# A change to a kernel

A Trainium2 kernel in raw Bass. Each change is traced through the code before it is run; then its result is given, and at the end why.

## The inputs

From the reference program:

~~~python
kernel_name = 'mk_conv_attn_hybrid_d4_conv_nhwc128_r2_65a61b'
~~~

The reference program's inputs, by name, type and shape:

~~~text
x: float32 [2, 32, 32, 64]
L0_conv_w_in: float32 [256, 64]
L0_conv_conv_w: float32 [128, 1, 3, 3]
L0_conv_conv_b: float32 [128]
L0_conv_x_proj_w: float32 [4, 40, 128]
L0_conv_dt_w: float32 [4, 128, 8]
L0_conv_dt_b: float32 [4, 128]
L0_conv_A_logs: float32 [512, 16]
L0_conv_Ds: float32 [512]
L0_conv_ln_w: float32 [128]
L0_conv_ln_b: float32 [128]
L0_conv_w_out: float32 [64, 128]
L1_conv_Wf: float32 [64, 64]
L1_conv_bf: float32 [64]
L1_conv_Wi: float32 [64, 64]
L1_conv_bi: float32 [64]
L1_conv_Wd: float32 [64, 64]
L1_conv_bd: float32 [64]
L1_conv_A_real: float32 [32, 7, 7]
L1_conv_A_imag: float32 [32, 7, 7]
L1_conv_B_real: float32 [32, 7, 7]
L1_conv_B_imag: float32 [32, 7, 7]
L2_attn_w_in: float32 [384, 64]
L2_attn_w_out: float32 [64, 128]
L2_attn_b_out: float32 [64]
L2_attn_ln_w: float32 [64]
L2_ffn_router_w: float32 [64, 8]
L2_ffn_router_b: float32 [8]
L2_ffn_expert_w: float32 [8, 64, 64]
L2_ffn_expert_b: float32 [8, 64]
L3_attn_v_matrix: float32 [4, 8, 1, 64, 64]
L3_attn_q_matrix: float32 [4, 8, 1, 64, 64]
L3_ffn_sigma: float32 [16]
L3_ffn_phi: float32 [2048, 16]
L3_ffn_M_u: float32 [4, 3, 64, 64]
L3_ffn_M_phi_plus: float32 [4, 16, 64, 64]
L3_ffn_M_phi_minus: float32 [4, 16, 64, 64]
L3_ffn_log_weights: float32 [4]
L3_ffn_gumbel: float32 [4]
~~~

## The kernel

This version passes the check below. Parts that the changes do not touch are left out, as marked.

~~~python
from contextlib import ExitStack
import numpy as np
import concourse.bass as bass
from concourse import mybir
F32 = mybir.dt.float32
F32R = mybir.dt.float32r
ALU = mybir.AluOpType
ACT = mybir.ActivationFunctionType
AX = mybir.AxisListType
ADD, SUB, MUL, MAX, MIN = ALU.add, ALU.subtract, ALU.mult, ALU.max, ALU.min
P = 128
B, H, W, C = 2, 32, 32, 64
L = H * W
HALF = L // 2
DI, NS, RANK = 128, 16, 8
DIRS = (1, 2, 3, 0)
ND = len(DIRS)
BLOCKS = ND * B
UNITS = BLOCKS * NS
# ... lines 20 to 26 left out
LAYERS, LH = 4, 8
KF = 16
# ... lines 29 to 34 left out
for _name, _n in (("ident", P), ("pair", P), ("pick", NS), ("low", 1), ("mean", P), ("center", P),
                  ("heads", P), ("split", P), ("merge", 4 * P), ("rank", E), ("sign", 1)):
# ... lines 37 to 40 left out
V_CONVB, V_D, V_LNW, V_LNB, V_BF, V_BI, V_BD, V_BOUT, NVEC = 0, 1, 5, 6, 7, 9, 11, 13, 14
# ... lines 42 to 51 left out
def wait(engine, sem, value):
    if isinstance(value, int) and value <= 0:
        return
    engine.wait_ge(sem, value)
def program(nc, x_cm, consts, vec, rows, w_in, conv_w, w_dt, w_bc, par, w_out, w_gate, ab, dft,
            w_qv, w_k, w_attn, w_router, w_expert, b_expert, v_t, q_t, phi, sigma, m_phi, m_u, out):
    with ExitStack() as ctx:
# ... lines 59 to 61 left out
        def sig(name):
            if name not in sems:
                sems[name] = ctx.enter_context(nc.semaphore(name))
            return sems[name]
# ... lines 66 to 76 left out
        ps = ctx.enter_context(nc.psum_tensor("ps", [P, 8, HALF], F32))
        def banks(a, n=2):
            return ps[:, a:a + n, :].rearrange("p a n -> p (a n)")
# ... lines 80 to 88 left out
        ident = con("ident")
        sel = sb("sel", [P, NS, P], F32R)
        PAD, FRONT, STACKED = 34 * 34, 22 * DI, 2 * HALF
        stack = sb("stack", [P, max(B * PAD + FRONT + STACKED, 8 * TOE)], F32R)
# ... lines 93 to 99 stand in the diff
        def take(n):
            a = cut[0]
            cut[0] += n
            assert cut[0] <= AREA, cut
            return area[:, a:a + n]
        xc = take(B * L).rearrange("p (b n) -> p b n", b=B)
        delta = take(2 * L).rearrange("p (s n) -> p s n", s=2)
        u_in = take(2 * L).rearrange("p (s n) -> p s n", s=2)
# ... lines 108 to 113 stand in the diff
        dft_sb = take(2 * L).rearrange("p (r n) -> p r n", r=2)
        ab_sb = take(P)[0:2 * KK].rearrange("p (f m) -> p f m", f=2)
        w_z = take(ND * P).rearrange("p (k m) -> p k m", k=ND)
        rows_high = take(HALF)
        w_rows = take(ND * 64).rearrange("p (k a m) -> p k a m", k=ND, a=2)
        spec = take(2 * L).rearrange("p (r n) -> p r n", r=4)
        ai2, bi2 = (take(L).rearrange("p (r n) -> p r n", r=2) for _ in range(2))
        size2, rstd = take(L), take(L)
        scaled_out = c_sb[:, 0, :]
        x_norm = prod[:, 0, :]
        mags, scales = y_first, squares
        rows_raw, rows_mask = tok[:, 0:4, :].rearrange("p j n -> p (j n)"), tok[:, 4:8, :].rearrange("p j n -> p (j n)")
        high = lambda t: t.bitcast(F32R)
        def c_raw(n):
            return rows_raw if n else y_first[:, 0:HALF]
        w_dt_sb = c_sb[0:RANK, 0, :].rearrange("p (a k m) -> p a k m", a=2, k=ND)
        w_front = state[:, 0:2, :].rearrange("p s n -> p (s n)")[:, 0:11 * DI]
        w_taps, w_in_sb = w_front[:, 0:9 * DI], w_front[:, 9 * DI:]
        convw_b = state[:, 2:4, :].rearrange("p s n -> p (s n)")[:, 0:9 * DI]
        cut[0] = 0
        xn1, sp_f, sp_i, sp_r, sp_a, sp_x, sp_d, sp_o, sp_v, sp_m, sp_n, sp_s = (take(L) for _ in range(12))
        cut[0] = 0
# ... lines 136 to 143 left out
        cut[0] = 0
        v_tok, q_e, q_t_sb, k_e, k_tok = (take(2 * L) for _ in range(5))
        cut[0] = tail
# ... lines 147 to 155 left out
        cut[0] = KF * TOE + 4 * L
# ... lines 157 to 163 left out
        cut[0] = later
# ... lines 165 to 168 left out
        cut[0] = tail
        fin = ln_c
        z_gate = sb("z_gate", [P, B, L])
        u_t = z_gate[:].rearrange("p b n -> p (b n)")[:, 0:2 * (HALF + 1)].rearrange("p (t n) -> p t n", t=2)
        w_gate_sb = sb("w_gate_sb", [P, 3, 2, 64])
        par_sb = sb("par_sb", [P, ND, 17])
        floors = sb("floors", [P, ND, NS])
# ... lines 176 to 183 left out
        front_hl = spare[:, B * PAD:B * PAD + FRONT].rearrange("p (s n) -> p s n", s=2)
        b_rows = spare[0:64, B * PAD + FRONT:B * PAD + FRONT + STACKED].rearrange("p (s n) -> p s n", s=2)
        xn_hl = sel[:].rearrange("p i m -> p (i m)").rearrange("p (s n) -> p s n", s=2)
        toep_hl = [t.rearrange("p (a s n) -> p a s n", a=2, s=2) for t in (
# ... lines 188 to 194 stand in the diff
                count[0] += 1
                ins.then_inc(sem, 1)
                if hold:
                    engine.wait_ge(sem, count[0])
            return link
        def block_of(u):
            n, i = divmod(u, NS)
            b, k = divmod(n, ND)
            return n, b, k, i
        def half(ap, h):
            return ap[:, h * HALF:(h + 1) * HALF]
        def c_landed(engine, u):
            engine.wait_ge(sig(f"c_in_{u % COPIES}"), 16 * (u // COPIES + 1))
        def scan_order(t, k):
            if k == 3:
                return t
            if k == 1:
                return t[:, ::-1]
            turned = t.rearrange("p (h w) -> p w h", h=H)
            return turned if k == 0 else turned[:, ::-1, ::-1]
        def part(view, k, h):
            return half(view, h) if k % 2 else view[:, 16 * h:16 * h + 16, :]
        def lines(t, k):
            return t if k % 2 else t.rearrange("p (w h) -> p w h", w=W)
# ... lines 219 to 239 stand in the diff
            return t[:, 0:HALF], t[:, HALF:L]
        tau, det = halves(sp_d)
        tau2, det2 = halves(sp_o)
        gap, lam2 = halves(sp_x)
# ... lines 244 to 251 left out
        def recurrence(dve, link):
# ... lines 253 to 255 left out
            def both(t):
                return t.unsqueeze(1).broadcast_to([P, 2, HALF])
# ... lines 258 to 319 left out
        def norm_dve(dve, link, n, src, dst):
            for u in range(UN):
                ins = dve.bn_stats(bn[:, u, :], units(src)[:, u, :])
# ... lines 323 to 330 left out
            dve.tensor_tensor(units(dst), units(ln_c), over(st_rstd, C), MUL).then_inc(sig("normed"), 1)
        def norm_act(act, link, n):
            act.wait_ge(sig("norm_var"), n)
            link(act.activation(st_rstd, st_var, ACT.Ln, bias=eps5[:], scale=1.0 / C))
            act.activation(st_rstd, st_rstd, ACT.Exp, scale=-0.5).then_inc(sig("norm_rstd"), 1)
        def filtered(engine, p, g):
            s, t = divmod(g, 2)
            wait(engine, sig("convolved"), 4 * p + g + 1)
            if g == 0:
                wait(engine, sig("mixed"), 2 * p)
            b = 0 if engine is nc.scalar else 1
            dst = filt[64 * s:64 * s + 64, :, b, t * HALF:(t + 1) * HALF].rearrange("p a (y n) -> p y a n", y=2)
            src = ps[64 * b:64 * b + 64, 2 + 2 * (g % 2):4 + 2 * (g % 2), :].rearrange("p y (a n) -> p y a n", a=2)
            if b == 0:
                engine.activation(dst, src, ACT.Copy).then_inc(sig("filtered_0"), 1)
            else:
                engine.tensor_copy(dst, src).then_inc(sig("filtered_1"), 1)
# ... lines 348 to 358 left out
        def copy_g(engine, l, copy, src):
# ... lines 360 to 363 left out
            for row in range(2):
                at = slice(64 * row, 64 * row + 64)
                copy(g_two[at, b, at], src[own, own], *extra)
            copy(g_sb[own, own], src[own, own], *extra).then_inc(sig(f"g_ready_{b}"), 1)
        def back(engine):
            engine.wait_ge(sig("mixed"), KF)
            h = 0 if engine is nc.scalar else 1
            dst = y_back[:, h * HALF:(h + 1) * HALF].rearrange("p (g n) -> p g n", n=P)[:, :, ::-1]
            src = ps[:, h, :].rearrange("p (g n) -> p g n", n=P)
            if h == 0:
                engine.activation(dst, src, ACT.Copy).then_inc(sig("back_0"), 1)
            else:
                engine.tensor_copy(dst, src).then_inc(sig("back_1"), 1)
        block = ctx.enter_context(nc.Block())
        @block.sync
        def _(sp):
            def load(name, dst, src):
                sp.dma_start(dst, src).then_inc(sig(name), 16)
# ... lines 382 to 384 left out
            load("conv_w_in", convw_b, conv_w.broadcast_to([P, 9 * DI]))
# ... lines 386 to 390 left out
            load("rows_in", rowb[:], rows.broadcast_to([P, NROW]))
# ... lines 392 to 396 left out
            load("out_gate_in", dft_sb[0:2 * KK, :, :], dft)
            sp.wait_ge(*after("phi_scaled"))
            sp.dma_start(phi_dram.ap(), phi_sb).then_inc(sig("phi_out"), 16)
# ... lines 400 to 419 stand in the diff
            load("linear_weights_in", v_sb, v_t)
            load("linear_weights_in", q_sb, q_t)
            sp.wait_ge(sig("dve_recurred"), 1)
# ... lines 423 to 428 left out
            sp.wait_ge(sig("m_added"), 4)
            load("ar_in", ar_in, m_u)
            sp.wait_ge(*after("attn_done"))
            sp.wait_ge(sig("phi_out"), 16)
            for odd, cols in ((0, HALF), (1, HALF + 1)):
                src = bass.AP(phi_dram, 640 * odd + 1 - odd, [[1, P], [2 * 640, KF], [1, cols]])
                sp.dma_start(toep[:, :, odd * HALF:odd * HALF + cols], src).then_inc(sig("toep_in"), 16)
            for h in range(2):
                sp.wait_ge(sig("out_ready"), h + 1)
                sp.dma_start(out[:, h * HALF:(h + 1) * HALF], fin[:, h * HALF:(h + 1) * HALF]).then_inc(sig("stored"), 16)
            sp.wait_ge(sig("stored"), 32)
        @block.gpsimd
        def _(pool):
# ... lines 442 to 448 left out
            pool.tensor_tensor(w_taps.rearrange("p (t d) -> p t d", t=9), w_in_sb[:, 0:DI].unsqueeze(1).broadcast_to([P, 9, DI]),
                               convw_b.rearrange("p (t d) -> p t d", t=9), MUL).then_inc(reach("taps_ready"), 1)
            pool.wait_ge(sig("pair_in"), 16)
            pool.tensor_copy(sel[:], con("pick").unsqueeze(2).broadcast_to([P, NS, P])).then_inc(reach("sel_ready"), 1)
# ... lines 453 to 457 left out
            def weigh(u):
                pool.wait_ge(sig("scanned"), u + 1)
                c_landed(pool, u)
                wait(pool, sig("summed"), u - PRODS + 1)
# ... lines 462 to 495 stand in the diff
            for u in range(UNITS - 1):
# ... lines 497 to 522 stand in the diff
                    signed(bi2, 3)
                elif (n, i) == (4, 14):
                    pool.wait_ge(sig("y_copied"), 1)
                    pool.tensor_tensor(y_first, y_first, z_gate[:, 0, :], MUL).then_inc(sig("first_gated"), 1)
            for n, u in enumerate(range(1, UN, 2)):
# ... lines 528 to 554 left out
        def _(act):
# ... lines 556 to 560 left out
            act.activation(small[:, 5:6], small[:, 4:5], ACT.Exp, scale=-0.5).then_inc(sig("gn_rstd"), 1)
            act.wait_ge(sig("gn_out"), 1)
            for b in range(B):
                own = slice(64 * b, 64 * b + 64)
                act.activation(pads[b][own, 1:33, 1:33], x_norm[own].rearrange("p (h w) -> p h w", h=H),
                               ACT.Copy).then_inc(sig("x_high"), 1)
            act.wait_ge(*after("taps_ready"))
            act.activation(front_hl[:, 0, :], w_front, ACT.Copy).then_inc(sig("front_high"), 1)
            act.wait_ge(sig("w_dt_done"), 1)
            act.activation(w_z, ps[:, 6, :].rearrange("p (k m) -> p k m", k=ND),
                           ACT.Copy).then_inc(sig("w_dt_ready"), 1)
            act.wait_ge(sig("par_min"), 1)
            act.activation(par_sb[:, :, 0:16], par_sb[:, :, 0:16], ACT.Exp).then_inc(sig("par_exp"), 1)
            act.wait_ge(*after("pick_logits"))
            act.activation(small[:, 40:44], small[:, 36:40], ACT.Exp, bias=small[:, 45:46]).then_inc(reach("pick_exp"), 1)
            def soft(n, step):
                b, k = divmod(n, ND)
                if step == "z":
                    wait(act, sig("delta_ready"), n)
                    act.wait_ge(sig("z_done"), n + 1)
                    bias = par_sb[:, k, 16:17]
                    act.activation(ta, banks(BANK["z", n]), ACT.Abs, bias=bias).then_inc(sig("abs_ready"), 1)
                    act.activation(tz, banks(BANK["z", n]), ACT.Relu, bias=bias).then_inc(sig("relu_ready"), 1)
                elif step == "exp":
                    act.wait_ge(sig("abs_ready"), n + 1)
                    act.activation(te, ta, ACT.Exp, scale=-1.0).then_inc(sig("exp_ready"), 1)
                elif step == "one_plus":
                    act.wait_ge(sig("exp_ready"), n + 1)
                    act.activation(tw, te, ACT.Identity, bias=1.0).then_inc(sig("w_ready"), 1)
                elif step == "log":
                    act.wait_ge(sig("w_ready"), n + 1)
                    act.activation(ta, tw, ACT.Ln).then_inc(sig("log_ready"), 1)
                elif step == "rest":
                    act.wait_ge(sig("log_ready"), n + 1)
                    act.activation(tw, tw, ACT.Identity, bias=1.0, scale=-1.0).then_inc(sig("rest_ready"), 1)
            def rows_round(n):
# ... lines 597 to 603 stand in the diff
                else:
                    act.activation(c_raw(0)[64:128], src[64:128], ACT.Copy)
                act.activation(high(rows_high[0:64]), src[0:64], ACT.Copy).then_inc(sig("rows_rounded"), 1)
            def rows_masked(n):
                act.wait_ge(sig("rows_rounded"), n + 1)
                act.activation(rows_mask[0:64], rows_high[0:64], ACT.Copy, scale=con("low")[0:64]).then_inc(sig("rows_masked"), 1)
            def make_decay(u):
# ... lines 611 to 618 stand in the diff
                act.activation(xc[:, b, :], banks((0, 6)[b]), ACT.Silu,
                               bias=vecs[:, V_CONVB:V_CONVB + 1]).then_inc(sig("xc_ready"), 1)
            act.wait_ge(sig("par_neg"), 1)
            act.preload_act_table_set("silu_and_others")
# ... lines 623 to 625 left out
            for step in ("z", "exp", "one_plus", "log", "rest"):
                soft(0, step)
            rows_round(0)
            for u in range(DECAYS):
                make_decay(u)
            def gate_out(b):
                act.wait_ge(sig("gate_done"), b + 1)
                act.activation(z_gate[:, b, :], banks(BANK["gate", b]), ACT.Silu).then_inc(sig("z_ready"), 1)
            def spec_step(step):
                mag, scale, scale_b = half(mags, 0), half(scales, 0), half(scales, 1)
                if step == 0:
                    act.wait_ge(sig("spec_done"), 1)
# ... lines 638 to 663 stand in the diff
                    ins = act.activation(scaled[:, i, :], ident, ACT.Copy, scale=small[:, 56 + i:57 + i])
                ins.then_inc(sig("scaled_set"), 1)
            def first_image(step):
                if step == 0:
                    act.wait_ge(sig("summed"), UNITS // 2)
                    act.activation(y_first, banks(6), ACT.Copy)
                    act.activation(squares, banks(6), ACT.Square).then_inc(sig("y_copied"), 1)
                elif step == 1:
                    act.wait_ge(sig("var_done"), 1)
                    act.wait_ge(sig("skip_added"), 1)
                    act.activation(rstd[0:64], banks(BANK["var", 0])[0:64], ACT.Ln, bias=eps5[0:64]).then_inc(sig("var_logged"), 1)
                    act.wait_ge(sig("var_logged"), 1)
                    act.activation(rstd[0:64], rstd[0:64], ACT.Exp, scale=-0.5).then_inc(sig("first_rstd"), 1)
            def serve(kind, i):
                if kind == "z":
                    soft(i, "z")
# ... lines 680 to 685 stand in the diff
                    act.wait_ge(sig("skip_done"), 1)
                    act.activation(rstd, banks(BANK["skip", 0]), ACT.Copy).then_inc(sig("skip_copied"), 1)
                else:
                    first_image(1)
# ... lines 690 to 694 left out
            act.wait_ge(sig("phi_out"), 16)
            for u in range(UNITS):
                n, i = divmod(u, NS)
                if u + DECAYS < UNITS:
# ... lines 699 to 708 stand in the diff
                    act.wait_ge(sig("out_gate_in"), 64)
                    act.activation(w_out_w[:], w_out_sb[:], ACT.Copy, scale=vecs[:, V_LNW:V_LNW + 1])
                    act.activation(w_out_b[:], w_out_sb[:], ACT.Copy,
                                   scale=vecs[:, V_LNB:V_LNB + 1]).then_inc(sig("out_scaled"), 1)
                elif (n, i) == (2, 8):
                    spec_step(2)
                elif (n, i) == (2, 13):
# ... lines 716 to 722 stand in the diff
                elif (n, i) == (BLOCKS - 1, 8):
                    weigh_ident()
            for h in range(2):
                act.wait_ge(sig("y_done"), h + 1)
                act.activation(half(squares, h), ps[:, 6 + h, :], ACT.Square).then_inc(sig("y_squared"), 1)
            for h in range(2):
                act.wait_ge(sig("y_var"), h + 1)
                own = half(rstd, h)[64:128]
                link(act.activation(own, ps[64:128, VAR_AT + h, :], ACT.Ln, bias=eps5[64:128]))
                act.activation(own, own, ACT.Exp, scale=-0.5).then_inc(sig("y_rstd"), 1)
            act.wait_ge(sig("gn_var"), 2)
            link(act.activation(small[:, 4:5], small[:, 3:4], ACT.Ln, bias=eps5[:]))
            act.activation(small[:, 5:6], small[:, 4:5], ACT.Exp, scale=-0.5).then_inc(sig("gn_rstd"), 1)
# ... lines 736 to 738 left out
            for r in range(2):
                bias = vecs[:, V_BD + r:V_BD + r + 1]
                ins = act.activation(pairs(sp_a)[:, r, :], ps[:, 4 + r, :], ACT.Abs, bias=bias)
            ins.then_inc(sig("gates_out"), 1)
            act.wait_ge(sig("gates_out"), 1)
            link(act.activation(sp_a, sp_a, ACT.Exp, scale=-1.0))
            act.activation(sp_a, sp_a, ACT.Ln, bias=1.0).then_inc(sig("gates_out"), 1)
            act.preload_act_table_set("sigmoid_and_others")
            for g, (dst, col) in enumerate(((sp_f, None), (sp_i, V_BI))):
                act.wait_ge(sig("gates_done"), 3 + g)
                for r in range(2):
                    bias = small[:, 26 + r:27 + r] if col is None else vecs[:, col + r:col + r + 1]
                    ins = act.activation(pairs(dst)[:, r, :], ps[:, 2 * g + r, :], ACT.Sigmoid, bias=bias)
                ins.then_inc(sig("gates_out"), 1)
            act.preload_act_table_set("natural_log_exp_and_others")
            def span_out(i):
                act.wait_ge(sig("m_summed"), i + 1)
                act.activation(w_seg.rearrange("p k (g e) -> p k g e", g=4)[:, :, 3 - i, :],
                               banks(6).rearrange("p (k e) -> p k e", k=KF), ACT.Copy).then_inc(sig("m_added"), 1)
            act.wait_ge(sig("trace_set"), 1)
            act.activation(sp_o, sp_d, ACT.Square).then_inc(sig("trace_sq"), 1)
# ... lines 760 to 765 left out
            act.activation(det2, det, ACT.Square).then_inc(sig("fourth_sq"), 1)
# ... lines 767 to 769 left out
            act.activation(r8_sq, r8, ACT.Square).then_inc(sig("eighth_sq"), 1)
            span_out(2)
            span_out(3)
            def to_tokens(n, dst, first=2):
                for h in range(2):
                    act.wait_ge(sig("turned"), 2 * n - 1 + h)
                    act.activation(dst[:, h * HALF:(h + 1) * HALF], ps[:, first + h, :],
                                   ACT.Copy).then_inc(sig("turned_out"), 1)
# ... lines 778 to 783 left out
            def v_and_q(h):
                act.wait_ge(sig("qv_done"), h + 1)
                act.activation(v_tok[:, h * L:(h + 1) * L], banks(2), ACT.Copy).then_inc(sig("v_out"), 1)
                act.wait_ge(sig("q_shifted"), h + 1)
                act.activation(q_e[:, h * L:(h + 1) * L], q_e[:, h * L:(h + 1) * L], ACT.Exp).then_inc(sig("q_exp"), 1)
            v_and_q(0)
            act.wait_ge(*after("k_turned"))
            act.activation(k_tok, ps[:, 4:8, :].rearrange("p a n -> p (a n)"), ACT.Copy).then_inc(reach("k_tok_ready"), 1)
            v_and_q(1)
            for h in range(2):
                act.wait_ge(sig("q_turned"), h + 1)
                act.activation(q_t_sb[:, h * L:(h + 1) * L], banks(2 * h), ACT.Copy).then_inc(sig("q_t_ready"), 1)
            for h in range(2):
                act.wait_ge(sig("attended"), h + 1)
                act.activation(xn[:, h * HALF:(h + 1) * HALF], ps[:, 6 + h, :], ACT.Identity,
                               bias=vecs[:, V_BOUT:V_BOUT + 1]).then_inc(sig("attended_out"), 1)
# ... lines 800 to 803 left out
            act.activation(gates[:, 0:P], gates[:, 0:P], ACT.Exp).then_inc(reach("r_exp"), 1)
            act.wait_ge(*after("g_turned"))
            act.activation(gates[:, 5 * P:6 * P], ps[:, 3, 0:P], ACT.Copy).then_inc(reach("g_t_ready"), 1)
# ... lines 807 to 810 left out
            for l in range(LAYERS):
                act.wait_ge(sig("t_done"), l + 1)
                act.activation(t_sb, ps[:, 3, :], ACT.Copy).then_inc(sig("t_out"), 1)
                act.wait_ge(sig("wt_done"), l + 1)
                act.activation(wt_sb, ps[:, 6, 0:P], ACT.Copy).then_inc(sig("wt_out"), 1)
                if l == 0:
                    act.wait_ge(sig("ar_in"), 16)
                    for i in range(4):
                        act.activation(ar_in[:, i, :], ar_in[:, i, :], ACT.Copy,
                                       scale=small[:, 56 + i:57 + i]).then_inc(sig("ar_weighted"), 1)
# ... lines 821 to 823 left out
            act.activation(wt_sb, ps[:, 6, 0:P], ACT.Copy).then_inc(reach("w_out_ready"), 1)
            def toep_high(k, parity, a):
                if not isinstance(k, int) or k >= 4:
                    act.wait_ge(sig("convolved"), 2 * (k - a) - 4)
                act.activation(toep_hl[parity][:, a, 0:1, :], toep[:, bass.ds(k, 1), :],
                               ACT.Copy).then_inc(sig("toep_high"), 1)
# ... lines 830 to 834 left out
            act.activation(xn_hl[:, 0, :], xn, ACT.Copy).then_inc(sig("xn_high"), 1)
            act.wait_ge(sig("turned"), 10)
            for t in range(2):
                act.activation(u_t[:, t, 1:HALF + 1].rearrange("p (q n) -> p q n", q=4),
                               banks(0).rearrange("p (q t n) -> p t q n", q=4, t=2)[:, t, :, ::-1],
                               ACT.Copy).then_inc(sig("u_t_ready"), 1)
# ... lines 841 to 843 left out
        def _(dve):
# ... lines 845 to 871 left out
            dve.tensor_scalar(floors[:], rates, STEP_MIN, None, MUL).then_inc(sig("par_neg"), 1)
# ... lines 873 to 892 left out
            link(dve.tensor_tensor(small[:, 56:60], hard, probs, ADD))
            dve.tensor_scalar(small[:, 60:64], small[:, 56:60], con("sign"), None, MUL).then_inc(reach("picked"), 1)
            dve.tensor_scalar(skip_w[:], con("center"), small[:, 24:25], None, MUL).then_inc(sig("skip_w_ready"), 1)
            def drive_unit(u):
# ... lines 897 to 910 stand in the diff
            dve.wait_ge(sig("relu_added"), 1)
            dve.wait_ge(sig("log_ready"), 1)
            dve.wait_ge(sig("rest_ready"), 1)
            dve.tensor_tensor(tz, tz, tw, ADD).then_inc(sig("rest_added"), 1)
            dve.wait_ge(sig("rest_added"), 1)
            dve.tensor_tensor(lines(delta[:, 0, :], 0), scan_order(tz, 0), scan_order(ta, 0),
                              ADD).then_inc(sig("delta_ready"), 1)
            dve.wait_ge(sig("rows_rounded"), 1)
            dve.scalar_tensor_tensor(b_rows[:, 0, :], rows_high[0:64], con("low")[0:64], ps[0:64, BANK["rows", 0], :],
                                     MUL, ADD).then_inc(sig("rows_ready"), 1)
            dve.wait_ge(sig("delta_ready"), 1)
            dve.tensor_tensor(lines(u_in[:, 0, :], 0), lines(delta[:, 0, :], 0),
                              scan_order(xc[:, 0, :], 0), MUL).then_inc(sig("u_ready"), 1)
# ... lines 924 to 933 stand in the diff
            dve.wait_ge(sig("summed"), UNITS - PRODS)
            for h in range(2):
                dve.tensor_tensor(half(prod[:, (UNITS - 1) % PRODS, :], h), half(state[:, (UNITS - 1) % STATES, :], h),
                                  half(c_sb[:, (UNITS - 1) % COPIES, :], h), MUL).then_inc(sig("weighed_last"), 1)
            for h in range(2):
                dve.wait_ge(sig("y_squared"), h + 1)
                dve.tensor_tensor(half(tz, h), ps[:, 6 + h, :], half(z_gate[:, 1, :], h), MUL).then_inc(sig("y_gated"), 1)
            dve.wait_ge(sig("first_rstd"), 1)
            dve.wait_ge(sig("skip_added"), 1)
            for h in range(2):
                dve.wait_ge(sig("y_rstd"), h + 1)
                dve.wait_ge(sig("l0_half"), h + 1)
                link(dve.tensor_tensor(half(scaled_out, h), ps[:, OUT_AT + h, :], half(rstd, h), MUL))
                link(dve.tensor_tensor(half(x_res[:], h), half(x_res[:], h), half(scaled_out, h), ADD))
            group_norm(x_res, 2)
            dve.tensor_scalar(xn1, x_res[:], small[:, 20:21], small[:, 5:6], SUB, MUL).then_inc(sig("gn_out"), 1)
# ... lines 950 to 956 stand in the diff
            quarters = lambda t: t.rearrange("p (q n t) -> p q n t", q=4, t=2)
            dve.tensor_tensor(quarters(xn_t)[:, :, ::-1, :], quarters(x_res[:]), quarters(banks(0)),
                              ADD).then_inc(reach("x2_ready"), 1)
# ... lines 960 to 964 left out
            q_banks = banks(0).rearrange("p (u h d) -> p u h d", u=8, h=HEADS)
            def q_half(h):
                st = small[:, 136 + 32 * h:168 + 32 * h]
                rep = st.rearrange("p (u h) -> p u h", u=8).unsqueeze(3).broadcast_to([P, 8, HEADS, DH])
# ... lines 969 to 1019 left out
            for u in range(UN):
# ... lines 1021 to 1025 left out
                dve.tensor_tensor(prods[u % 4].rearrange("p (e c) -> p e c", e=E),
                                  ps[:, 4 + u % 4, :].rearrange("p (e c) -> p e c", e=E),
                                  g2[:, u, :].unsqueeze(2).broadcast_to([P, E, C]), MUL).then_inc(sig("weighted"), 1)
# ... lines 1029 to 1043 left out
            for l in range(LAYERS):
                dve.wait_ge(sig("s_done"), l + 1)
                wait(dve, sig("wt_done"), l)
                for b in range(B):
                    r = slice(64 * b, 64 * b + 64)
                    ins = dve.scalar_tensor_tensor(is_sb[r, r], ps[r, 4, r], 1.0 / (L * LH), con("ident")[r, r],
                                                   MUL, ADD)
                ins.then_inc(sig("is_ready"), 1)
# ... lines 1052 to 1055 left out
            def toep_low(k, parity, a):
                dve.wait_ge(sig("toep_high"), k + 1)
                rows = toep_hl[parity]
                dve.tensor_tensor(rows[:, a, 1:2, :], toep[:, bass.ds(k, 1), :],
                                  rows[:, a, 0:1, :].bitcast(F32), SUB).then_inc(sig("toep_low"), 1)
# ... lines 1061 to 1075 left out
        def _(pe):
# ... lines 1077 to 1095 left out
            def gate(b):
                if b == 0:
                    pe.wait_ge(sig("relu_ready"), 1)
# ... lines 1099 to 1111 left out
            def project_rows(n):
                b, k = divmod(n, ND)
                for what in range(2):
                    for h in range(2):
                        at = 32 * (2 * what + h)
                        mm = pe.matmul(ps[at:at + 32, BANK["rows", n], :], w_rows[:, k, what, :],
                                       part(scan_order(xc[:, b, :], k), k, h), start=True, stop=True)
                mm.then_inc(sig("rows_done"), 1)
            def slot_free(at):
                kind, i = slots[at - 3]
                pe.wait_ge(sig(FREED[kind]), i + 1)
            def spread_b(u):
                n, b, k, i = block_of(u)
                if i == 0:
                    pe.wait_ge(sig("rows_ready"), n + 1)
                for h in range(2):
                    at = 32 * h
# ... lines 1129 to 1134 stand in the diff
                    if b == 0:
                        pe.wait_ge(sig("z_ready"), 2)
                        pe.wait_ge(sig("skip_w_ready"), 1)
                    else:
                        pe.wait_ge(sig("y_copied"), 1)
                    for h in range(2):
                        pe.matmul(ps[:, 6 + h, :], skip_w[:], half(xc[:, b, :], h), start=True, stop=False,
                                  skip_group_check=True)
                if u < UNITS - 1:
                    pe.wait_ge(sig("weighed"), u + 1)
                for h in range(2):
                    if u == UNITS - 1:
                        pe.wait_ge(sig("weighed_last"), h + 1)
                    mm = pe.matmul(ps[:, 6 + h, :], con("center"), half(prod[:, u % PRODS, :], h),
                                   start=False, stop=(u % (UNITS // 2) == UNITS // 2 - 1), skip_group_check=True)
                    if u == UNITS - 1:
                        mm.then_inc(sig("y_done"), 1)
                if u < UNITS - 1:
# ... lines 1153 to 1198 left out
            gate(0)
            pe.wait_ge(sig("consts_in"), 16)
            scanned, done = -1, 0
            for at in range(3, len(slots)):
                kind, i = slots[at]
                if (kind, i) == ("b", 4):
                    gate(1)
# ... lines 1206 to 1216 stand in the diff
            pe.wait_ge(sig("scanned"), UNITS - 1)
            pe.wait_ge(sig("first_gated"), 1)
            for h in range(2):
                project_out(0, h, y_first)
            for u in range(done, UNITS):
                sum_state(u)
            for h in range(2):
                pe.wait_ge(sig("y_squared"), h + 1)
                pe.matmul(ps[64:128, VAR_AT + h, :], con("mean")[:, 0:64], half(squares, h),
                          start=True, stop=True).then_inc(sig("y_var"), 1)
                pe.wait_ge(sig("y_gated"), h + 1)
                project_out(1, h, tz)
            pair_mean(2)
            pe.wait_ge(sig("gn_out"), 2)
            for bank, lhs in ((6, split), (4, w_gate_sb[:, 2]), (0, w_gate_sb[:, 0]), (2, w_gate_sb[:, 1])):
                for r in range(2):
                    for h in range(2):
                        mm = pe.matmul(ps[64 * h:64 * h + 64, bank + r, :], lhs[:, r, :], half(xn1, h),
# ... lines 1235 to 1239 left out
            for i in range(4):
                wait(pe, sig("m_added"), i)
# ... lines 1242 to 1318 left out
            for u in range(UN):
                if u == 4:
                    pe.wait_ge(*after("gates_ready"))
                    pe.transpose(ps[:, 3, 0:P], gates[:, P:2 * P], ident).then_inc(reach("g_turned"), 1)
# ... lines 1323 to 1337 left out
            for l in range(LAYERS):
# ... lines 1339 to 1352 left out
                wait(pe, sig("wt_out"), l)
                pe.matmul(ps[:, 6, 0:P], is_sb, wt_sb if l else ident, start=True, stop=True).then_inc(sig("wt_done"), 1)
# ... lines 1355 to 1358 left out
            pe.transpose(ps[:, 6, 0:P], wt_sb, ident).then_inc(reach("w_turned"), 1)
# ... lines 1360 to 1367 left out
            def convolve(p, parity, g):
# ... lines 1369 to 1371 left out
                for b in range(B):
                    wait(pe, sig(f"filtered_{b}"), 4 * p + g - 1)
                first = 0 if s == 0 else HALF + t
                for q in range(4):
                    j = 2 * q + (t ^ s)
                    for i, (x_part, row_part) in enumerate(((0, 0), (0, 1), (1, 0))):
                        for y in range(q // 2, 2):
                            at = max(q, 2 * y)
# ... lines 1380 to 1420 left out
            for g in (3, 2, 1, 0):
                lo, hi = SPANS[g]
                bank, at = lo // 256, lo % 256
# ... lines 1424 to 1439 left out
def constants():
# ... lines 1441 to 1454 left out
    for r in range(2):
        part("split")[:, r * 64:(r + 1) * 64] = p[:, None] == (q // 32 * 64 + r * 32 + q % 32)[None, :]
        for h in range(2):
            at = part("merge")[64 * h:64 * h + 64, (2 * h + r) * P:(2 * h + r + 1) * P]
            at[:] = (q // 32 * 64 + r * 32 + q % 32)[:, None] == p[None, :]
    k, t = np.arange(KK), np.arange(L)
    at = (12 + k[:, None] // 7) * (t[None, :] // W) + (12 + k[:, None] % 7) * (t[None, :] % W)
# ... lines 1462 to 1464 left out
def layouts(i):
# ... lines 1466 to 1484 left out
    rows = np.concatenate([i["L2_attn_ln_w"], i["L2_ffn_router_b"],
# ... lines 1486 to 1537 left out
~~~

## The check

Each version is built for the chip and then run in the instruction-level simulator with its race detector on. The run must end, and the outputs must be finite and agree with the reference within bounds. A version can fail by a data race, a semaphore race, a deadlock, NaN or inf, wrong values, a read of memory that it has not written, or a refusal by the build. The simulator fills memory that was never written with NaN and refuses most reads of bytes that still belong to an earlier tile.

## Change 1, to the kernel above

~~~diff
--- before.py
+++ after.py
@@ -93,7 +93,7 @@
         merge = con("merge").rearrange("p (h r m) -> p h r m", h=2, r=2)
         split = con("split").rearrange("p (r m) -> p r m", r=2)
         AREA = 36 * L - 640
-        DECAYS, STATES, PRODS, COPIES = 4, 4, 3, 3
+        DECAYS, STATES, PRODS, COPIES = 3, 4, 3, 3
         LAG = 2
         area = sb("area", [P, AREA])
         cut = [0]
@@ -108,6 +108,7 @@
         decay = take(DECAYS * L).rearrange("p (s n) -> p s n", s=DECAYS)
         state = take(STATES * L).rearrange("p (s n) -> p s n", s=STATES)
         prod = take(PRODS * L).rearrange("p (s n) -> p s n", s=PRODS)
+        aid = take(L)
         c_sb = take(COPIES * L).rearrange("p (s n) -> p s n", s=COPIES)
         y_first, squares = take(L), take(L)
         tz, ta, te, tw = take(L), take(L), take(L), take(L)
@@ -188,7 +189,7 @@
             spare[:, 0:4 * TOE], spare[:, 4 * TOE:8 * TOE])]
         sig_sb = sb("sig_sb", [2 * KF, 4])
         phi_dram = nc.dram_tensor("phi_scaled", [2 * KF, 640], F32)
-        c_dram = nc.dram_tensor("c_rows", [BLOCKS, NS, L], F32)
+        c_dram = nc.dram_tensor("c_rows", [BLOCKS, 2, NS, L], F32)
         def chainer(engine, sem):
             count = [0]
             def link(ins, hold=True):
@@ -219,21 +220,26 @@
         EXTRA = {1: ("spec", 0), 2: ("spec", 1), 3: ("skip", 0), 5: ("var", 0)}
         JOB_BEFORE = {2: ("gate", 0)}
         for _n in range(BLOCKS - 1):
-            JOB_BEFORE[NS * _n + 5] = ("z", _n + 1)
-            JOB_BEFORE[NS * _n + 9] = ("rows", _n + 1)
+            _first = NS * _n + (5 if _n == 0 else 3)
+            JOB_BEFORE[_first] = ("z", _n + 1)
+            JOB_BEFORE[_first + 3] = ("rows", _n + 1)
+            JOB_BEFORE[_first + 6] = ("soft", _n + 1)
             if _n in EXTRA:
                 JOB_BEFORE[NS * _n + 13] = EXTRA[_n]
+        AIDED = [NS * _n + _i for _n in range(1, BLOCKS) for _i in ((1, 7, 12) if _n < BLOCKS - 1 else (1, 5, 9, 12))]
         slots = []
         for _u in range(UNITS):
             if _u in JOB_BEFORE:
                 slots.append(JOB_BEFORE[_u])
-            slots.append(("b", _u))
+            slots.append(("a" if _u in AIDED else "b", _u))
         BANK = {turn: 2 * (at % 3) for at, turn in enumerate(slots)}
         BANK["z", 0], BANK["rows", 0], BANK["gate", 1] = 4, 2, 6
-        FREED = {"z": "relu_ready", "b": "scanned", "rows": "rows_rounded", "gate": "z_ready", "spec": "spec_out",
+        FREED = {"z": "relu_ready", "b": "scanned", "a": "scanned", "soft": "delta_ready", "rows": "rows_rounded", "gate": "z_ready", "spec": "spec_out",
                  "skip": "skip_copied", "var": "var_logged"}
         SERVED = {u - 3: turn for u, turn in JOB_BEFORE.items() if u > 2}
         OUT_AT, VAR_AT = BANK["b", UNITS - 3], BANK["b", UNITS - 2]
+        def own_drives(u):
+            return u - sum(v < u for v in AIDED)
         def drive_pair(u):
             return banks(BANK["b", u])
         def halves(t):
@@ -400,20 +406,30 @@
             def c_rows_out(n):
                 sp.wait_ge(sig("rows_rounded"), n + 1)
                 src = c_raw(n)
-                for h in range(2):
-                    at = 64 + 32 * h
-                    sp.dma_start(c_dram.ap()[n, :, h * HALF:(h + 1) * HALF],
-                                 src[at:at + NS, :]).then_inc(sig("c_rows_out"), 16)
+                for what in ((0, 1) if n else (1,)):
+                    for h in range(2):
+                        at = 64 * what + 32 * h
+                        sp.dma_start(c_dram.ap()[n, what, :, h * HALF:(h + 1) * HALF],
+                                     src[at:at + NS, :]).then_inc(sig("c_rows_out"), 16)
+            def b_row_in(v):
+                at = AIDED.index(v)
+                if at:
+                    sp.wait_ge(sig("scanned"), AIDED[at - 1] + 1)
+                n, i = divmod(v, NS)
+                sp.wait_ge(sig("c_rows_out"), 32 + 64 * n)
+                sp.dma_start(aid, c_dram.ap()[n, 0, i:i + 1, :].broadcast_to([P, L])).then_inc(sig("b_in"), 16)
             c_rows_out(0)
             for u in range(UNITS):
                 n, i = divmod(u, NS)
                 if i == 0:
-                    sp.wait_ge(sig("c_rows_out"), 32 * (n + 1))
+                    sp.wait_ge(sig("c_rows_out"), 32 + 64 * n)
                 wait(sp, sig("weighed"), u - COPIES + 1)
                 sp.dma_start(c_sb[:, u % COPIES, :],
-                             c_dram.ap()[n, i:i + 1, :].broadcast_to([P, L])).then_inc(sig(f"c_in_{u % COPIES}"), 16)
+                             c_dram.ap()[n, 1, i:i + 1, :].broadcast_to([P, L])).then_inc(sig(f"c_in_{u % COPIES}"), 16)
                 if i == 10 and n < BLOCKS - 1:
                     c_rows_out(n + 1)
+                if u + 3 in AIDED:
+                    b_row_in(u + 3)
             sp.wait_ge(sig("l0_half"), 2)
             for i in range(4):
                 load("m_in", m_in[i], m_phi[:, i])
@@ -462,34 +478,24 @@
                 k = block_of(u)[2]
                 pool.tensor_tensor(scan_order(prod[:, u % PRODS, :], k), lines(state[:, u % STATES, :], k),
                                    lines(c_sb[:, u % COPIES, :], k), MUL).then_inc(sig("weighed"), 1)
-            def soft_sum(n, step):
-                if step == 0:
-                    pool.wait_ge(sig("exp_ready"), n + 1)
-                    pool.tensor_tensor(tz, tz, te, ADD).then_inc(sig("relu_added"), 1)
-                elif step == 1:
-                    pool.wait_ge(sig("relu_added"), n + 1)
-                    pool.wait_ge(sig("rest_ready"), n + 1)
-                    pool.tensor_tensor(tz, tz, tw, ADD).then_inc(sig("rest_added"), 1)
-                elif step == 2:
-                    pool.wait_ge(sig("rest_added"), n + 1)
-                    pool.wait_ge(sig("log_ready"), n + 1)
-                    wait(pool, sig("decayed"), NS * (n - 1))
-                    k = n % ND
-                    pool.tensor_tensor(lines(delta[:, n % 2, :], k), scan_order(tz, k), scan_order(ta, k),
-                                       ADD).then_inc(sig("delta_ready"), 1)
-                else:
-                    b, k = divmod(n, ND)
-                    pool.wait_ge(sig("delta_ready"), n + 1)
-                    wait(pool, sig("driven"), NS * (n - 1))
-                    pool.tensor_tensor(lines(u_in[:, n % 2, :], k), lines(delta[:, n % 2, :], k),
-                                       scan_order(xc[:, b, :], k), MUL).then_inc(sig("u_ready"), 1)
+            def soft_sum(n):
+                b, k = divmod(n, ND)
+                pool.wait_ge(sig("delta_ready"), n + 1)
+                wait(pool, sig("driven"), own_drives(NS * (n - 1)))
+                pool.tensor_tensor(lines(u_in[:, n % 2, :], k), lines(delta[:, n % 2, :], k),
+                                   scan_order(xc[:, b, :], k), MUL).then_inc(sig("u_ready"), 1)
+            def aid_drive(v):
+                n, at = v // NS, AIDED.index(v)
+                pool.wait_ge(sig("u_ready"), n + 1)
+                pool.wait_ge(sig("b_in"), 16 * (at + 1))
+                pool.tensor_tensor(aid, aid, u_in[:, n % 2, :], MUL).then_inc(sig("pool_driven"), 1)
             def split_rows(n):
                 pool.wait_ge(sig("rows_masked"), n)
-                wait(pool, sig("b_spread"), NS * (n - 1))
+                wait(pool, sig("b_spread"), own_drives(NS * (n - 1)))
                 pool.tensor_tensor(b_rows[:, n % 2, :], rows_raw[0:64], rows_mask[0:64], ADD).then_inc(sig("rows_ready"), 1)
-            def pair_sum(t, made, name):
-                pool.wait_ge(sig(made), 1)
-                pool.tensor_tensor(t[:, 0:HALF], t[:, 0:HALF], t[:, HALF:L], ADD).then_inc(sig(name), 1)
+            def pair_sum(t, made):
+                pool.wait_ge(sig("spec_act"), made)
+                pool.tensor_tensor(t[:, 0:HALF], t[:, 0:HALF], t[:, HALF:L], ADD).then_inc(sig("spec_pool"), 1)
             def signed(dst, r):
                 pool.tensor_scalar(dst[:, 0, :], spec[:, r, :], -1.0, None, MUL)
                 pool.tensor_copy(dst[:, 1, :], spec[:, r, :]).then_inc(sig("signed"), 1)
@@ -497,26 +503,28 @@
                 n, i = divmod(u, NS)
                 weigh(u)
                 if n < BLOCKS - 1:
-                    if i in (4, 6, 8, 10):
-                        soft_sum(n + 1, (i - 4) // 2)
-                    elif i == 9:
+                    if i == (12 if n == 0 else 10):
+                        soft_sum(n + 1)
+                    elif i == (8 if n == 0 else 6):
                         split_rows(n + 1)
+                if u + 3 in AIDED:
+                    aid_drive(u + 3)
                 if (n, i) == (1, 14):
-                    pair_sum(mags, "spec_sq", "mag_sq")
+                    pair_sum(mags, 1)
                 elif (n, i) == (3, 1):
-                    pair_sum(scales, "scale_logs", "scale_sum")
+                    pair_sum(scales, 2)
                 elif (n, i) == (3, 12):
-                    pool.wait_ge(sig("scale_exp"), 1)
+                    pool.wait_ge(sig("spec_act"), 3)
                     for r in range(2):
                         ins = pool.tensor_tensor(spec[:, r, :], half(scales, 0), spec[:, r, :], MUL)
-                    ins.then_inc(sig("spec_ready"), 1)
+                    ins.then_inc(sig("spec_pool"), 1)
                 elif (n, i) == (3, 14):
                     pool.wait_ge(sig("skip_copied"), 1)
                     pool.tensor_tensor(x_res[:], x_res[:], rstd, ADD).then_inc(sig("skip_added"), 1)
                 elif (n, i) == (4, 12):
-                    pair_sum(size2, "size_sq", "size_ready")
+                    pair_sum(size2, 4)
                 elif (n, i) == (5, 12):
-                    pool.wait_ge(sig("spec_ready"), 1)
+                    pool.wait_ge(sig("spec_pool"), 3)
                     signed(ai2, 1)
                 elif (n, i) == (5, 14):
                     pool.wait_ge(sig("spec_out"), 2)
@@ -597,7 +605,7 @@
                 act.wait_ge(sig("rows_done"), n + 1)
                 wait(act, sig("rows_ready"), n)
                 if n:
-                    wait(act, sig("c_rows_out"), 32 * n)
+                    wait(act, sig("c_rows_out"), 64 * n - 32)
                 src = ps[:, BANK["rows", n], :]
                 if n:
                     act.activation(rows_raw, src, ACT.Copy)
@@ -611,8 +619,14 @@
                 n, b, k, i = block_of(u)
                 if i == 0:
                     act.wait_ge(sig("delta_ready"), n + 1)
-                wait(act, sig("scanned"), u - DECAYS + 1)
-                act.activation(decay[:, u % DECAYS, :], delta[:, n % 2, :], ACT.Exp, bias=floors[:, k, i:i + 1],
+                if u in AIDED:
+                    kind, before = slots[slots.index(("a", u)) - 3]
+                    act.wait_ge(sig(FREED[kind]), before + 1)
+                    dst = banks(BANK["a", u])
+                else:
+                    wait(act, sig("scanned"), u - DECAYS + 1)
+                    dst = decay[:, u % DECAYS, :]
+                act.activation(dst, delta[:, n % 2, :], ACT.Exp, bias=floors[:, k, i:i + 1],
                                scale=par_sb[:, k, i:i + 1]).then_inc(sig("decayed"), 1)
             def conv_out(b):
                 act.wait_ge(sig("conv_done"), b + 1)
@@ -638,26 +652,26 @@
                     act.activation(spec[:, 0:2, :].rearrange("p r n -> p (r n)"), banks(BANK["spec", 0]), ACT.Copy).then_inc(sig("spec_out"), 1)
                     act.wait_ge(sig("spec_out"), 1)
                     act.activation(mags, spec[:, 0:2, :].rearrange("p r n -> p (r n)"),
-                                   ACT.Square).then_inc(sig("spec_sq"), 1)
+                                   ACT.Square).then_inc(sig("spec_act"), 1)
                 elif step == 1:
                     act.wait_ge(sig("spec_done"), 2)
                     act.activation(spec[:, 2:4, :].rearrange("p r n -> p (r n)"), banks(BANK["spec", 1]), ACT.Copy, scale=0.1).then_inc(sig("spec_out"), 1)
                 elif step == 2:
-                    act.wait_ge(sig("mag_sq"), 1)
+                    act.wait_ge(sig("spec_pool"), 1)
                     link(act.activation(scale, mag, ACT.Ln, bias=eps8[:]))
                     link(act.activation(mag, scale, ACT.Exp, scale=0.5))
                 elif step == 3:
                     act.activation(scale_b, mag, ACT.Ln, bias=eps8[:])
                     link(act.activation(scale, mag, ACT.Exp, scale=-1.0))
-                    act.activation(scale, scale, ACT.Ln, bias=1.0).then_inc(sig("scale_logs"), 1)
+                    act.activation(scale, scale, ACT.Ln, bias=1.0).then_inc(sig("spec_act"), 1)
                 elif step == 4:
-                    act.wait_ge(sig("scale_sum"), 1)
+                    act.wait_ge(sig("spec_pool"), 2)
                     link(act.activation(scale, scale, ACT.Exp, scale=-1.0))
-                    act.activation(scale, scale, ACT.Copy, scale=0.95).then_inc(sig("scale_exp"), 1)
+                    act.activation(scale, scale, ACT.Copy, scale=0.95).then_inc(sig("spec_act"), 1)
                 elif step == 5:
-                    act.wait_ge(sig("spec_ready"), 1)
+                    act.wait_ge(sig("spec_pool"), 3)
                     act.activation(size2.rearrange("p (r n) -> p r n", r=2), spec[:, 0:2, :],
-                                   ACT.Square).then_inc(sig("size_sq"), 1)
+                                   ACT.Square).then_inc(sig("spec_act"), 1)
             def weigh_ident():
                 act.wait_ge(*after("picked"))
                 for i in range(8):
@@ -680,6 +694,12 @@
                 elif kind == "rows":
                     rows_round(i)
                     rows_masked(i)
+                elif kind == "soft":
+                    k = i % ND
+                    act.wait_ge(sig("soft_done"), i)
+                    wait(act, sig("decayed"), NS * (i - 1))
+                    act.activation(lines(delta[:, i % 2, :], k), scan_order(banks(BANK["soft", i]), k),
+                                   ACT.Copy).then_inc(sig("delta_ready"), 1)
                 elif kind == "spec":
                     spec_step(i)
                 elif kind == "skip":
@@ -699,10 +719,10 @@
                     make_decay(u + DECAYS)
                 if u in SERVED:
                     serve(*SERVED[u])
-                if i == 3 and n < BLOCKS - 1:
+                if i == (3 if n == 0 else 1) and n < BLOCKS - 1:
                     soft(n + 1, "exp")
                     soft(n + 1, "one_plus")
-                elif i == 4 and n < BLOCKS - 1:
+                elif i == (4 if n == 0 else 2) and n < BLOCKS - 1:
                     soft(n + 1, "log")
                     soft(n + 1, "rest")
                 elif (n, i) == (0, 13):
@@ -716,7 +736,7 @@
                     spec_step(3)
                 elif (n, i) == (3, 8):
                     spec_step(4)
-                elif (n, i) == (4, 1):
+                elif (n, i) == (4, 3):
                     first_image(0)
                 elif (n, i) == (4, 8):
                     spec_step(5)
@@ -897,14 +917,19 @@
                 n, b, k, i = block_of(u)
                 if i == 0:
                     dve.wait_ge(sig("u_ready"), n + 1)
-                dve.wait_ge(sig("b_spread"), u + 1)
+                dve.wait_ge(sig("b_spread"), own_drives(u) + 1)
                 dve.tensor_tensor(drive_pair(u), drive_pair(u), u_in[:, n % 2, :], MUL).then_inc(sig("driven"), 1)
             def scan_unit(u):
                 dve.wait_ge(sig("decayed"), u + 1)
-                dve.wait_ge(sig("driven"), u + 1)
                 wait(dve, sig("weighed"), u - STATES + 1)
-                dve.tensor_tensor_scan(state[:, u % STATES, :], decay[:, u % DECAYS, :], drive_pair(u), 0.0,
-                                       MUL, ADD).then_inc(sig("scanned"), 1)
+                if u in AIDED:
+                    dve.wait_ge(sig("pool_driven"), AIDED.index(u) + 1)
+                    dve.tensor_tensor_scan(state[:, u % STATES, :], banks(BANK["a", u]), aid, 0.0,
+                                           MUL, ADD).then_inc(sig("scanned"), 1)
+                else:
+                    dve.wait_ge(sig("driven"), own_drives(u) + 1)
+                    dve.tensor_tensor_scan(state[:, u % STATES, :], decay[:, u % DECAYS, :], drive_pair(u), 0.0,
+                                           MUL, ADD).then_inc(sig("scanned"), 1)
             dve.wait_ge(sig("exp_ready"), 1)
             dve.wait_ge(sig("relu_ready"), 1)
             dve.tensor_tensor(tz, tz, te, ADD).then_inc(sig("relu_added"), 1)
@@ -924,10 +949,10 @@
             drive_unit(0)
             for u in range(UNITS):
                 early = u + 1 not in JOB_BEFORE
-                if early and u + 1 < UNITS:
+                if early and u + 1 < UNITS and u + 1 not in AIDED:
                     drive_unit(u + 1)
                 scan_unit(u)
-                if not early:
+                if not early and u + 1 not in AIDED:
                     drive_unit(u + 1)
             dve.wait_ge(sig("scanned"), UNITS)
             c_landed(dve, UNITS - 1)
@@ -950,7 +975,7 @@
             dve.wait_ge(sig("gates_done"), 1)
             dve.tensor_copy(sp_x, banks(6)).then_inc(sig("x_out"), 1)
             dve.wait_ge(sig("signed"), 2)
-            dve.wait_ge(sig("size_ready"), 1)
+            dve.wait_ge(sig("spec_pool"), 4)
             recurrence(dve, link)
             dve.sem_inc(sig("dve_recurred"), 1)
             dve.wait_ge(*after("l1_done"))
@@ -1129,6 +1154,13 @@
                     mm = pe.matmul(ps[:, BANK["b", u] + h, :], sel[at:at + 32, i, :], b_rows[at:at + 32, n % 2, :],
                                    start=True, stop=True)
                 mm.then_inc(sig("b_spread"), 1)
+            def soft_terms(n, h):
+                pe.wait_ge(sig("log_ready"), n + 1)
+                pe.wait_ge(sig("rest_ready"), n + 1)
+                for at, term in enumerate((tz, te, tw, ta)):
+                    mm = pe.matmul(ps[:, BANK["soft", n] + h, :], ident, half(term, h), start=(at == 0), stop=(at == 3))
+                if h == 1:
+                    mm.then_inc(sig("soft_done"), 1)
             def sum_state(u):
                 n, b, k, i = block_of(u)
                 if u % (UNITS // 2) == 0:
@@ -1206,11 +1238,15 @@
                 slot_free(at)
                 if kind == "b":
                     spread_b(i)
-                else:
+                elif kind == "soft":
+                    soft_terms(i, 0)
+                elif kind != "a":
                     job(kind, i)
-                if slots[at - 3][0] == "b":
+                if slots[at - 1][0] == "soft":
+                    soft_terms(slots[at - 1][1], 1)
+                if slots[at - 3][0] in ("a", "b"):
                     scanned = slots[at - 3][1]
-                if i >= 4 or kind != "b":
+                if (i >= 4 or kind != "b") and kind != "soft":
                     for u in range(done, min(done + 2, scanned - LAG + 1)):
                         sum_state(u)
                         done = u + 1
~~~

### Trace

1. The hunks, in order:
 - `DECAYS` goes from 4 to 3, and `aid = take(L)` is added after `prod`. `state` and `prod` move down by L; `c_sb` stays where it was.
 - `c_dram` gains a B/C dimension.
 - The schedule moves z, rows and soft jobs to 5, 8, 11 (block 0) or 3, 6, 9 (blocks 1 to 6). `AIDED` units become slots of kind "a", and `own_drives` counts the others.
 - SP: `c_rows_out` also writes B rows for n≥1, and `b_row_in` broadcasts one into `aid`.
 - Pool: `soft_sum` shrinks to the `u_in` product, `aid_drive` is added, and the spectrum semaphores merge into `spec_act` and `spec_pool`.
 - ACT: the decay of an aided unit goes to PSUM. A "soft" serve is added, the soft steps move earlier, and `first_image(0)` moves from (4,1) to (4,3).
 - DVE: counts are adjusted, and the aided scan reads PSUM decay with `aid`.
 - PE: `soft_terms` is added, "a" slots do no spread matmul, and sums are skipped on soft slots.

2. Space. `decay` loses L and `aid` takes L, so the total is unchanged. `aid` occupies the old third `prod` slot. Its first write is the DMA for unit 17, and its reader is that unit's scan. Closed.

3. Row DMA counts. `c_rows_out(0)` adds 32 and each later call adds 64, so block n ends at 32+64n. SP waits for `32 + 64 * n`, and ACT waits for 64n-32 before rewriting the raw rows. `b_row_in(17)` runs at u=14, after `c_rows_out(1)` at u=10, and needs 96. Unit 28's call runs at u=25, before u=26 issues more. Each wait equals everything issued so far, so later increments cannot fill it. Closed.

4. Lifetime of `aid`. SP waits for `scanned` of the previous aided unit, Pool waits `16 * (at + 1)` and multiplies in place, and the scan waits for `pool_driven`. For the `u_in` WAR, `soft_sum(n)` waits for DVE drives through block n-2. Pool's own earlier reads are covered because `weigh(v)` waited for the scan that followed them. Closed.

5. Operand legality. The aided scan has one PSUM tensor (decay) and one SBUF tensor (`aid`), and Pool touches only SBUF. The Trainium skill (PSUM) allows VectorE at most one PSUM tensor input, which holds here. ACT writes fp32 to PSUM. Closed.

6. Is an aided decay bank free? For i=7 the slots are b5, rows, b6, a7, so ACT waits for scanned≥6 of that block at trip i=4. Scan 5 needs decay 5, and decays through 6 were issued by trip 3. For i=12 in block 7 the slot three back is a9, and `FREED["a"]` is `scanned`. Closed.

7. Does the soft job of block 0 close a circle? The slots run b8, b9, b10, soft, b11. ACT at u=8 issues decay 11, then waits for `soft_done`. PE issues half 0 after scan 8, then b11 after scan 9, then half 1. Scan 9 needs decay 9 and drive 10, both available. For blocks n≥1, trip i=6 needs scan 7, while decays through 9 are out. Closed.

8. The softplus sum is relu + exp + (1-w) + log, held in `tz, te, tw, ta`, with start on term 0 and stop on term 3. Each half lies in its own bank. Closed.

9. The spectrum semaphores alternate between ACT and Pool: made 1, 2, 3, 4 against pool 1, 2, 3, 4. Each producer waits for the other before its next increment. Closed.

10. The move of `first_image(0)`. It waits `sig("summed"), UNITS // 2`, that is 64, then raises `y_copied`. PE's `sum_state(64)` has u % 64 == 0 and b=1, so it starts with `pe.wait_ge(sig("y_copied"), 1)`. The question is what ACT must pass before (4,3) reaches `first_image(0)`.

11. ACT's trip u=67. It first runs `make_decay(70)`, which needs scanned≥68. Then `if u in SERVED: serve(*SERVED[u])`. Block 4 has `_first` = 64+3 = 67, so `JOB_BEFORE[67]` = ("z", 5) and `JOB_BEFORE[70]` = ("rows", 5). `SERVED` subtracts 3, so `SERVED[67]` = ("rows", 5). `rows_round(5)` begins with `act.wait_ge(sig("rows_done"), n + 1)`, which is 6. Only after that serve does the elif chain reach (4,3). So ACT waits for the rows job of block 5 before it copies the first image.

12. PE around there. The slots are b64, a65, b66, z5, b67, b68, b69, rows5, b70. With `LAG` = 2 the exclusive limit for sums is scanned-1:
 - at z5 the slot three back is b64, limit 63;
 - at b67 it is a65, limit 64, so sums reach 63;
 - at b68 it is b66, limit 65, so `sum_state(64)` is called.
 This assumes `done` has caught up.

13. Has `done` caught up? The limits of preceding slots are 58 at b61, 59 at b62 and b63, 60 at b64, 61 at a65 and 62 at b66. They grow by at most one per slot while PE may do two, and the skipped soft slot lies well before. So `done` is 64 at b68. Even two sums late, b69 (three back is z5, limit still 65) would call `sum_state(64)` before the rows slot. Either way it precedes `project_rows(5)`.

14. Can ACT get past earlier? Scan 67 needs drive 67. Since 68 is not in `JOB_BEFORE`, DVE also drives 68 first. PE's iteration at b68 spreads before it sums, so both drives exist, and scan 67 then completes. `make_decay(70)` passes and ACT stands at `rows_done`≥6.

15. The circle: PE stands in `sum_state(64)` waiting for `y_copied`. ACT, the only engine that raises it in the printed lines, stands in `rows_round(5)` waiting for `rows_done` 6. That is raised by `project_rows(5)`, later in PE's program. `rows_done` rises once per call, and rows 0 to 4 give 5.

16. Was it so before? Formerly `first_image(0)` sat at trip 65 and rows was served at trip 70, since its job came before unit 73. The copy preceded the rows wait, so the collision is new.

17. Weighing. The data paths of `aid`, the PSUM decay and the DMA counts close. The circle of steps 11 to 15 follows from program order alone, so it holds on every schedule and arrives in block 4, before any output is stored. The forecast is a deadlock between ACT and PE.

Verdict before the run: it deadlocks (chance of passing: 5 in 100).

### Result

The version deadlocked.

~~~text
DeadlockException: Deadlock detected!
simulate(): machine quiescent with 42 timeline(s) still parked — deadlock:
  core 0 I-1520: parked on SemWait { wait: SyncWait { sync_type: semaphore, id: 178, ant_name: Some("rows_done"), wait_mode: sem_ge_imm, wait_value: Some(6), wait_reg: None }, receive_overhead_ns: 4 }
  core 0 I-2458: parked on SemWait { wait: SyncWait { sync_type: semaphore, id: 136, ant_name: Some("b_spread"), wait_mode: sem_ge_imm, wait_value: Some(60), wait_reg: None }, receive_overhead_ns: 7 }
  core 0 I-268: parked on SemWait { wait: SyncWait { sync_type: semaphore, id: 116, ant_name: Some("weighed"), wait_mode: sem_ge_imm, wait_value: Some(68), wait_reg: None }, receive_overhead_ns: 0 }
  core 0 I-3970: parked on SemWait { wait: SyncWait { sync_type: semaphore, id: 146, ant_name: Some("y_copied"), wait_mode: sem_ge_imm, wait_value: Some(1), wait_reg: None }, receive_overhead_ns: 29 }
[cut]
~~~

## Trying a fix

Steps 10 to 15 found this fault: I-1520, waiting for `rows_done` 6, matches ACT in `rows_round(5)`; I-3970, waiting for `y_copied` 1, matches PE in `sum_state(64)`. The `(4, 3)` branch set it off. The copy must precede that serve, outside the trips 1 and 2 taken by earlier branches: trip 0.

~~~diff
--- before.py
+++ after.py
@@ -737,5 +737,5 @@
                 elif (n, i) == (3, 8):
                     spec_step(4)
-                elif (n, i) == (4, 3):
+                elif (n, i) == (4, 0):
                     first_image(0)
                 elif (n, i) == (4, 8):
~~~

At trip 64 ACT has issued decay 67 and served z 5. PE can then pass scans 64 and 65, reach b67 and make sum 63, so `summed` reaches 64 without a later ACT action. `y_copied` then precedes `rows_round(5)`. The new risk is the earlier wait, which needs PE's sums to have caught up, as step 13 counts; the last blocks, never reached so far, might hide a second fault, but their printed counts close. Chance of passing: 87 in 100.

The patched version passed the check.

The patched version passed (not run on a chip), so the cycle is gone. The patch replaces only the change's move of the copy; the rest of the change stays. Trip 0 is not forced, as the cause has it: earlier branches take 1 and 2 only inside the `elif` chain, and a separate `if` could copy at trip 65 or 66. At trip 0 the `summed` wait stands ahead of decay 68 and of the block 5 `exp` and `one_plus` steps on ACT.

## Why change 1 failed

Within a trip `serve` runs before the `elif` chain. A one-off increment raised in that chain must therefore belong to a trip before the one that serves a job which PE issues after its wait for that increment. Here the job is rows 5, served in trip 67 since `_first` became 67.

The cycle follows from program order in the code, so a chip would hang too (not run).

The trace in hindsight. The forecast was right, by the true cause. Steps 11 to 15 decided it.

The recount agrees: limits 58, 59, 59, 60, 61, 62, 63, 64 and 65 from b61 to b68, and `make_decay(70)` needing 68.

The result settles the doubt in step 13 whether `done` had caught up: `b_spread` stopped below 60, which is `own_drives(69) + 1`, so b69 was never spread and PE stood in the b68 iteration. Step 15 relied on printed lines alone for who raises `y_copied`, and the body of `job`, which must call `project_rows(5)`, is left out; the pass of the patched version fits both. That pass supports steps 2 to 9 in the simulator only.

To carry over. When jobs in a hand-ordered schedule move earlier, list for each engine the new order of its waits and increments within each trip, and check that a one-off signal another engine needs before producing a job is raised before the wait for that job. Here that meant comparing `SERVED` with the `elif` chain below it.
